# A change to a kernel

A Trainium2 kernel in raw Bass. Each change is traced through the code before it is run; then its result is given, and at the end why.

## The inputs

From the reference program:

~~~python
kernel_name = 'mk_prb_d1_jaxref_r8_0e0523'
~~~

The reference program's inputs, by name, type and shape:

~~~text
L0_attn_x: float32 [32, 256, 128]
L0_attn_Wq: float32 [128, 128]
L0_attn_bq: float32 [128]
L0_attn_Wk: float32 [128, 128]
L0_attn_bk: float32 [128]
L0_attn_Wv: float32 [128, 128]
L0_attn_bv: float32 [128]
L0_attn_Wl: float32 [128, 128]
L0_attn_bl: float32 [128]
L0_attn_Wo: float32 [128, 128]
L0_attn_bo: float32 [128]
L0_ffn_gate_w: float32 [128, 8]
L0_ffn_gate_b: float32 [8]
L0_ffn_w1: float32 [8, 128, 512]
L0_ffn_b1: float32 [8, 512]
L0_ffn_w2: float32 [8, 512, 128]
L0_ffn_b2: float32 [8, 128]
L0_ffn_ln_g: float32 [128]
L0_ffn_ln_b: float32 [128]
~~~

## The kernel

This version passes the check below. Parts that the changes do not touch are left out, as marked.

~~~python
from contextlib import ExitStack
import numpy as np
import concourse.bass as bass
from concourse import mybir
from concourse.alu_op_type import AluOpType as ALU
F32 = mybir.dt.float32
F32R = mybir.dt.float32r
ACT = mybir.ActivationFunctionType
AX = mybir.AxisListType
P = 128
D = 128
SEQ = 256
BLK = 512
T = BLK // P
H = 16
HD = D // H
PL = H // 4
E = 8
FF = 512
FC = FF // P
NCH = E * FC
EPS = 1e-5
TEMP = 0.9
# ... lines 24 to 26 left out
LAG = 8
DVE_CHUNKS = (0, 2, 4, 6)
PSLOTS = 2
UNITS = H
# ... lines 31 to 42 stand in the diff
          ln_g, ln_b, out):
    NB = x.shape[0] * x.shape[1] // BLK
    x_blk = x.rearrange("(b s) (p u) d -> b p s (u d)", s=2, u=2)
    out_blk = out.rearrange("(b s) (p u) d -> b p s (u d)", s=2, u=2)
    with ExitStack() as ctx:
        def sb(name, shape, dt=F32):
            return ctx.enter_context(nc.sbuf_tensor(name, shape, dt))
        def ps(name, shape):
            return ctx.enter_context(nc.psum_tensor(name, shape, F32))
        def sem(name):
            return ctx.enter_context(nc.semaphore(name))
        q_dram = nc.dram_tensor("q_dram", [4, 32, PL, BLK], F32).ap()
        k_dram = nc.dram_tensor("k_dram", [4, 32, PL, BLK], F32).ap()
        m_dram = nc.dram_tensor("m_dram", [4, PL, BLK], F32).ap()
        g_dram = nc.dram_tensor("g_dram", [E, BLK], F32).ap()
        o_dram = nc.dram_tensor("o_dram", [4, 32, PL, BLK], F32).ap()
        w1_hi, w1_lo = sb("w1_hi", [P, NCH, P], F32R), sb("w1_lo", [P, NCH, P], F32R)
        w2_hi, w2_lo = sb("w2_hi", [P, NCH, P], F32R), sb("w2_lo", [P, NCH, P], F32R)
        wq_hi, wq_lo = sb("wq_hi", [P, D], F32R), sb("wq_lo", [P, D], F32R)
        wk_hi, wk_lo = sb("wk_hi", [P, D], F32R), sb("wk_lo", [P, D], F32R)
        wv_hi, wv_lo = sb("wv_hi", [P, D], F32R), sb("wv_lo", [P, D], F32R)
        gw_hi, gw_lo = sb("gw_hi", [P, E], F32R), sb("gw_lo", [P, E], F32R)
# ... lines 65 to 73 left out
        ident = sb("ident", [P, P])
        gw_raw = sb("gw_raw", [P, E])
        before = sb("before", [P, E, E])
        pause = sb("pause", [P, 1])
        half = sb("half", [P, T])
# ... lines 79 to 85 stand in the diff
        mx = sb("mx", [P, T, H])
        mT = sb("mT", [H, BLK], F32R)
        prob = sb("prob", [P, PSLOTS, 2, BLK])
# ... lines 89 to 94 stand in the diff
        gT = sb("gT", [E, BLK])
        G = sb("G", [P, E, BLK])
        h = sb("h", [P, HRING, BLK])
        h_hi, h_lo = sb("h_hi", [P, RING, BLK], F32R), sb("h_lo", [P, RING, BLK], F32R)
# ... lines 99 to 102 left out
        up_ps = ps("up_ps", [P, 2, BLK])
        y_ps = ps("y_ps", [P, 2, BLK])
        s_ps = ps("s_ps", [P, 2, 2, BLK])
        a_ps, b_ps = y_ps[:, 0, :], y_ps[:, 1, :]
# ... lines 107 to 117 stand in the diff
        rstd_ready = sem("rstd_ready")
        xn_ready = sem("xn_ready")
        xres_ready = sem("xres_ready")
        xT_ps_ready = sem("xT_ps_ready")
        xT_step = sem("xT_step")
        qkvg_ps = sem("qkvg_ps")
        strips_set = sem("strips_set")
        strips_stored = sem("strips_stored")
        qk_split = sem("qk_split")
        v_ready = sem("v_ready")
        z_step = sem("z_step")
        keep_step = sem("keep_step")
        qk_stored = sem("qk_stored")
# ... lines 131 to 134 left out
        mT_ready = sem("mT_ready")
        m_stored = sem("m_stored")
        m_loaded = sem("m_loaded")
        exp_done = sem("exp_done")
        av_done = sem("av_done")
        o_out = sem("o_out")
# ... lines 141 to 144 left out
        base_ready = sem("base_ready")
        gexp_ready = sem("gexp_ready")
        gate_step = sem("gate_step")
        gT_ps_ready = sem("gT_ps_ready")
# ... lines 149 to 155 stand in the diff
        split_step = sem("split_step")
        down_done = sem("down_done")
        acc_step = sem("acc_step")
        accT_ps_ready = sem("accT_ps_ready")
        ln2_step = sem("ln2_step")
        rstd2_ready = sem("rstd2_ready")
        fin_step = sem("fin_step")
        out_done = sem("out_done")
        W_SMALL = 16 * 18
        LN1, LN2, ZST, KEEP, GST, NORM = 3, 4, 3, 6, 4, 2
        ACC = 2 * E
        def unit(n):
            return n // 4, n % 2 * 2, n // 2 % 2
        def gelus(b, n):
            return b * (2 * NCH - len(DVE_CHUNKS)) + 2 * (n + 1) - sum(m <= n for m in DVE_CHUNKS)
        def lows(b, n):
            return b * (NCH - len(DVE_CHUNKS)) + n + 1 - sum(m <= n for m in DVE_CHUNKS)
        def split_of(b, n):
# ... lines 174 to 179 stand in the diff
        w2_v = w2.rearrange("e (c p) d -> p (e c) d", p=P)
        halves = [w1_v[:, 0:4, :], w1_v[:, 4:8, :], w2_v[:, 0:16, :], w2_v[:, 16:32, :]]
        block = ctx.enter_context(nc.Block())
        @block.sync
        def _(sp):
            sp.dma_start(x_sb[:, :, :].rearrange("p (s u) d -> p s (u d)", s=2), x_blk[0]).then_inc(x_in, 16)
# ... lines 186 to 191 left out
            def store_qk():
                for dram, t, src in ((q_dram, q_hl, (0, 0, 1)), (k_dram, k_hl, (0, 1, 0))):
                    for c in range(3):
                        sp.dma_start(dram[:, 8 * c:8 * c + 8, :, :].rearrange("j r g n -> (r g) j n"),
                                     t[:, src[c], :].bitcast(F32)).then_inc(qk_stored, 16)
            def load_qk():
                for side, planes in enumerate((slice(0, PL // 2), slice(PL // 2, PL))):
                    for strips, dram in ((Qs, q_dram), (Ks, k_dram)):
                        sp.dma_start(strips[:, planes, :].bitcast(F32),
                                     dram[:, :, planes, :].rearrange("j r g n -> (j r) g n")).then_inc(qk_loaded[side], 16)
            def store_o(planes):
# ... lines 203 to 232 stand in the diff
                    sp.wait_ge(qk_split, w_split)
                    store_qk()
                sp.wait_ge(o_out, w_olast)
                store_o(slice(PL // 2, PL))
                sp.wait_ge(o_stored, w_o2)
                sp.dma_start(num[:, :], o_dram[:, 0:8, :, :].rearrange("j r g n -> (r g) j n")).then_inc(o_loaded, 16)
                sp.dma_start(den[:, :], o_dram[:, 8:16, :, :].rearrange("j r g n -> (r g) j n")).then_inc(o_loaded, 16)
                if not last:
                    sp.wait_ge(qk_stored, w_qks)
                    sp.wait_ge(scores_ready, w_scores)
                    load_qk()
            sp.wait_ge(qk_split, 4)
            store_qk()
            sp.wait_ge(qk_stored, 96)
            sp.wait_ge(strips_stored, 128)
            load_qk()
            block_moves(0, x_blk[1], first=True)
            with sp.Fori(0, NB - 2) as i:
                block_moves(i + 1, x_blk[2:NB][i])
            block_moves(NB - 1, x_blk[NB - 1], last=True)
        @block.gpsimd
        def _(pool):
            nc.gpsimd.memset(ident[:, :], 0.0)
            nc.gpsimd.memset(before[:, :, :], 1.0)
            nc.gpsimd.memset(half[:, :], -0.5).then_inc(const_ready, 1)
            pool.wait_ge(const_ready, 1)
            nc.gpsimd.affine_select(out=ident[:, :], in_=ident[:, :], compare_op=ALU.not_equal, fill=1.0,
                                    base=0, pattern=[[-1, P]], channel_multiplier=1).then_inc(const_ready, 1)
            nc.gpsimd.affine_select(out=before[:, :, :], in_=before[:, :, :], compare_op=ALU.is_gt, fill=0.0,
                                    base=0, pattern=[[1, E], [-1, E]], channel_multiplier=0).then_inc(const_ready, 1)
            pool.wait_ge(const_ready, 3)
            def rstd_of(b):
                pool.wait_ge(ln1_step, b * LN1 + 3)
                nc.gpsimd.tensor_tensor(rstd[:, :], vare[:, :], half[:, :], ALU.pow).then_inc(rstd_ready, 1)
            def residual(b, first):
                if not first:
                    pool.wait_ge(base_ready, b)
                pool.wait_ge(x_in, b * 16 + 16)
                nc.gpsimd.tensor_tensor(xres[:, :, :], x_sb[:, :, :], res_bias[:, :].unsqueeze(1).broadcast_to((P, T, D)),
                                        ALU.add).then_inc(xres_ready, 1)
            def low_part(b, n):
                pool.wait_ge(gelu_done, gelus(b, n))
                if n >= RING:
                    pool.wait_ge(down_done, b * NCH + n - RING + 1)
                nc.gpsimd.tensor_tensor(h_lo[:, n % RING, :], h[:, n % HRING, :], h_hi[:, n % RING, :].bitcast(F32),
                                        ALU.subtract).then_inc(lo_done, 1)
# ... lines 279 to 319 stand in the diff
                             (b2_sb[:, :], b2t), (gb_bc[:, :], gate_b.partition_broadcast(P)),
# ... lines 321 to 326 left out
                    act.dma_start(dram[j, 24:32], Ks[0:8, :, :].bitcast(F32)).then_inc(strips_stored, 16)
# ... lines 328 to 334 stand in the diff
                    act.wait_ge(av_done, b * UNITS + n - PSLOTS + 1)
                nc.scalar.activation(prob[:, n % PSLOTS], s_ps[:, n % 2], ACT.Exp, scale=SCALE).then_inc(exp_done, 1)
            def gelu(b, n, stage_free):
                act.wait_ge(up_done, b * NCH + n + 1)
                if n >= HRING:
                    act.wait_ge(*split_of(b, n - HRING))
                nc.scalar.activation(h[:, n % HRING, :], up_ps[:, n % 2, :], ACT.Gelu, bias=b1_sb[:, n:n + 1]).then_inc(gelu_done, 1)
                if n in DVE_CHUNKS:
                    return
                if n == STAGE + 1:
                    act.wait_ge(*stage_free)
# ... lines 346 to 372 stand in the diff
                count = [0]
# ... lines 374 to 403 left out
            def norm_stats(b, src, st, agg, ve, steps, per):
                for t in range(T):
                    last = nc.vector.bn_stats(st[:, t, :], src(t))
# ... lines 407 to 409 left out
                for t in range(T):
                    last = nc.vector.bn_aggr(agg[:, t, :], st[:, t, :])
# ... lines 412 to 414 left out
            def ln1_stats(b):
                dve.wait_ge(x_in, b * 16 + 16)
                norm_stats(b, lambda t: x_sb[:, t, :], stats, mv, vare, ln1_step, LN1)
            def ln1_apply(b):
                dve.wait_ge(rstd_ready, b + 1)
                for t in range(T):
# ... lines 421 to 452 stand in the diff
                nc.vector.tensor_tensor(cmp_b[:, :, :, :], other, mine, ALU.is_gt).then_inc(keep_step, 1)
                dve.wait_ge(keep_step, b * KEEP + 2)
                nc.vector.tensor_tensor(cmp_a[:, :, :, :].rearrange("p t e f -> p t (e f)"),
                                        cmp_a[:, :, :, :].rearrange("p t e f -> p t (e f)"),
                                        before[:, :, :].rearrange("p e f -> p (e f)").unsqueeze(1).broadcast_to((P, T, E * E)),
                                        ALU.mult).then_inc(keep_step, 1)
                dve.wait_ge(keep_step, b * KEEP + 4)
# ... lines 460 to 467 stand in the diff
                g, j, s = unit(n)
                dve.wait_ge(scores_ready, b * 2 * UNITS + n + 1)
                heads = slice(4 * j + g, 4 * j + g + 5, 4)
                nc.vector.tensor_reduce(mx[:, 2 * s:2 * s + 2, heads].rearrange("p u j -> p j u"),
                                        s_ps[:, n % 2].rearrange("p j (u k) -> p j u k", u=2),
                                        axis=AX.X, op=ALU.max).then_inc(max_done, 1)
            def take_mT(b, first):
                dve.wait_ge(mT_ps_ready, b + 1)
                if not first:
                    dve.wait_ge(m_stored, b * 16)
# ... lines 478 to 483 stand in the diff
                dve.wait_ge(gate_step, b * GST + 2)
                nc.vector.reciprocal(gsum[:, :], gsum[:, :]).then_inc(gate_step, 1)
                dve.wait_ge(gate_step, b * GST + 3)
                nc.vector.tensor_tensor(gate[:, :, :], gexp[:, :, :], gsum[:, :].unsqueeze(2).broadcast_to((P, T, E)),
                                        ALU.mult).then_inc(gate_step, 1)
            def take_gT(b, first):
# ... lines 490 to 496 stand in the diff
                    dve.wait_ge(o_stored, b * 32)
                nc.vector.tensor_copy(o_sb[:, g, :], up_ps[:, g % 2, :]).then_inc(o_out, 1)
            def attn_norm(b):
                dve.wait_ge(o_loaded, b * 32 + 32)
# ... lines 501 to 510 stand in the diff
                if n == STAGE:
                    dve.wait_ge(*stage_free)
                dve.wait_ge(gelu_done, gelus(b, n))
                nc.vector.tensor_copy(h_hi[:, n % RING, :], h[:, n % HRING, :]).then_inc(split_step, 1)
                dve.wait_ge(split_step, split_of(b, n)[1] - 1)
                nc.vector.tensor_tensor(h_lo[:, n % RING, :], h[:, n % HRING, :], h_hi[:, n % RING, :].bitcast(F32),
                                        ALU.subtract).then_inc(split_step, 1)
            def gate_y(b, e):
                if e == 0:
                    dve.wait_ge(g_loaded, b * 16 + 16)
                dve.wait_ge(down_done, b * NCH + FC * (e + 1))
                if e >= 2:
                    dve.wait_ge(acc_step, b * ACC + 2 * e - 1)
                dst = accT[:, :] if e == 0 else y_g[:, :]
                nc.vector.scalar_tensor_tensor(dst, y_ps[:, e % 2, :], b2_sb[:, e:e + 1], G[:, e, :], ALU.add, ALU.mult).then_inc(acc_step, 1)
            def add_y(b, e):
                if e == 0:
                    return
                dve.wait_ge(acc_step, b * ACC + 2 * e)
                nc.vector.tensor_tensor(accT[:, :], accT[:, :], y_g[:, :], ALU.add).then_inc(acc_step, 2 if e == E - 1 else 1)
# ... lines 531 to 610 stand in the diff
                nc.tensor.matmul(dst, w_hi, m_hi, start=first, stop=False)
                nc.tensor.matmul(dst, w_lo, m_hi, start=False, stop=False)
                return nc.tensor.matmul(dst, w_hi, m_lo, start=False, stop=last)
            def setup():
# ... lines 615 to 617 left out
                nc.tensor.transpose(a_ps[:, D:2 * D], xn[:, 2, :], ident[:, :]).then_inc(setup_pe, 1)
                pe.wait_ge(dve_const, 4)
                nc.tensor.matmul(b_ps[:, 0:D], base[:, 1, :], xres[:, 0, :], start=True, stop=True)
                nc.tensor.matmul(b_ps[:, D:2 * D], base[:, 2, :], xn[:, 3, :], start=True, stop=True)
# ... lines 622 to 650 stand in the diff
                if n == 0:
                    pe.wait_ge(qk_loaded[0], b * 32 + 32)
                if n == UNITS // 2:
                    pe.wait_ge(qk_loaded[1], b * 32 + 32)
                if n >= 2:
                    pe.wait_ge(max_done, b * UNITS + n - 1)
                for u in range(2):
                    for d in range(2):
                        rows = slice(32 * (j + d), 32 * (j + d) + 24)
                        last = nc.tensor.matmul(s_ps[:, n % 2, d, u * SEQ:(u + 1) * SEQ],
# ... lines 661 to 663 left out
            def make_mT(b):
                pe.wait_ge(max_done, b * UNITS + UNITS)
                for t in range(T):
                    last = nc.tensor.transpose(mT_ps[:, t * P:(t + 1) * P], mx[:, t, :], ident[:, :])
                last.then_inc(mT_ps_ready, 1)
            def soft_scores(b, n):
# ... lines 670 to 672 left out
                if n >= 2:
                    pe.wait_ge(exp_done, b * UNITS + n - 1)
                for u in range(2):
                    for d in range(2):
                        rows = slice(32 * (j + d), 32 * (j + d) + 25)
                        last = nc.tensor.matmul(s_ps[:, n % 2, d, u * SEQ:(u + 1) * SEQ],
                                                Ks[rows, g, s * SEQ + u * P:s * SEQ + (u + 1) * P],
                                                Qs[rows, g, s * SEQ:(s + 1) * SEQ], start=True, stop=True)
# ... lines 681 to 688 stand in the diff
                for u in range(2):
                    for d in range(2):
                        rows = slice(32 * (j + d), 32 * (j + d) + 2 * HD)
                        last = nc.tensor.matmul(up_ps[rows, g % 2, s * SEQ:(s + 1) * SEQ], V1[:, 2 * s + u, 4 * (j + d) + g, :],
                                                prob[:, n % PSLOTS, d, u * SEQ:(u + 1) * SEQ], start=u == 0, stop=u == 1)
# ... lines 694 to 701 stand in the diff
                pe.wait_ge(*b_ps_used)
                for t in range(T):
# ... lines 704 to 724 stand in the diff
                              first=c == 0, last=c == FC - 1).then_inc(down_done, 1)
            def make_accT(b):
                pe.wait_ge(acc_step, b * ACC + ACC)
# ... lines 728 to 738 stand in the diff
                for n in range(UNITS):
# ... lines 740 to 791 stand in the diff
    from concourse.bass_utils import run_bass_kernel_spmd as _run
    a = {n: np.ascontiguousarray(v) for n, v in inputs.items()}
    chan = np.arange(D).reshape(4, PL, HD).transpose(2, 1, 0).reshape(-1)
# ... lines 795 to 817 left out
~~~

## The check

Each version is built for the chip and then run in the instruction-level simulator with its race detector on. The run must end, and the outputs must be finite and agree with the reference within bounds. A version can fail by a data race, a semaphore race, a deadlock, NaN or inf, wrong values, a read of memory that it has not written, or a refusal by the build. The simulator fills memory that was never written with NaN and refuses most reads of bytes that still belong to an earlier tile. The race detector takes semaphore waits and drains, with what follows from them, as order. Queue order serves between TensorE's matmuls and transposes, except in the row-tile case below; on another engine it does not order a compute instruction's write after an earlier compute instruction's read, whatever the distance. It also counts as data races, when nothing orders them, two engines on one PSUM bank and 32-partition quadrant, reads included; two matmuls from different row tiles of one tiling mode into one bank and quadrant; and two Pool instructions in which different Q7 cores both read or both write the same 16 partitions, the cores being counted from each operand's start partition. A wait on an engine's compute instruction covers its earlier compute instructions. Most reads of SBUF or PSUM bytes last written under another tensor's name are refused, padding included.

## Change 1, to the kernel above

~~~diff
--- before.py
+++ after.py
@@ -31,12 +31,14 @@
 MAX0 = 10
 NORM_AT = 6
 WO_AT = 10
+STORE_AT = 18
 MT_AT = 28
 STAGE = 6
 DOWN_AT = (-1, -1, -1, 0, 1, 2, 3, 4)
-GT_AT = 1
 ACCT_AT = 6
 XT_AT = 8
+LOGIT_AT = 10
+GEXP_AT = 13
 QK_AT = 11
 UP0_AT = 13
 def build(nc, x, wq, bq, wk, bk, wv, bv, wl, wlp, bl, blp, wo, bo, gate_w, gate_b, w1, b1t, w2, b2t,
@@ -79,7 +81,6 @@
         x_sb = sb("x_sb", [P, T, D])
         stats, mv, vare, rstd = sb("stats", [P, T, 6]), sb("mv", [P, T, 2]), sb("vare", [P, T]), sb("rstd", [P, T])
         xn = sb("xn", [P, T, D])
-        xT_next = sb("xT_next", [P, 2, BLK], F32R)
         xT = sb("xT", [P, 2, BLK], F32R)
         Qs, Ks = sb("Qs", [P, PL, BLK], F32R), sb("Ks", [P, PL, BLK], F32R)
         V1 = sb("V1", [P, T, H, 2 * HD])
@@ -89,6 +90,7 @@
         o_sb = sb("o_sb", [P, PL, BLK])
         num, den = sb("num", [P, BLK]), sb("den", [P, BLK])
         xres, base = sb("xres", [P, T, D]), sb("base", [P, T, D])
+        z0 = sb("z0", [P, T, E])
         z, gexp, gate = sb("z", [P, T, E]), sb("gexp", [P, T, E]), sb("gate", [P, T, E])
         keep, gmax, gsum = sb("keep", [P, T, E]), sb("gmax", [P, T]), sb("gsum", [P, T])
         cmp_a, cmp_b = sb("cmp_a", [P, T, E, E]), sb("cmp_b", [P, T, E, E])
@@ -107,11 +109,10 @@
         mT_ps = s_ps[0:H, 0, 0, :]
         w_in = sem("w_in")
         stage_in = [sem("stage_in0"), sem("stage_in1")]
-        stage_used = sem("stage_used")
+        w_ready = [sem(f"w_ready{n}") for n in range(4)]
         small_ready = sem("small_ready")
         const_ready = sem("const_ready")
         dve_const = sem("dve_const")
-        w_hi_done = sem("w_hi_done")
         setup_pe = sem("setup_pe")
         x_in = sem("x_in")
         ln1_step = sem("ln1_step")
@@ -149,7 +150,6 @@
         gT_ready = sem("gT_ready")
         g_stored = sem("g_stored")
         g_loaded = sem("g_loaded")
-        xT_moved = sem("xT_moved")
         up_done = sem("up_done")
         gelu_done = sem("gelu_done")
         lo_done = sem("lo_done")
@@ -174,6 +174,14 @@
             if n in DVE_CHUNKS:
                 return split_step, b * 2 * len(DVE_CHUNKS) + 2 * DVE_CHUNKS.index(n) + 2
             return lo_done, lows(b, n)
+        def split_w(engine, n):
+            stage = G[:, 4 * (n % 2):4 * (n % 2) + 4, :].rearrange("p a (b c) -> p (a b) c", c=P)
+            hi, lo = ((w1_hi, w1_lo), (w2_hi, w2_lo))[n // 2]
+            at = slice(16 * (n % 2), 16 * (n % 2) + 16)
+            engine.wait_ge(stage_in[n % 2], 16 * (n // 2) + 16)
+            engine.tensor_copy(hi[:, at, :], stage).then_inc(w_ready[n], 1)
+            engine.wait_ge(w_ready[n], 1)
+            engine.tensor_tensor(lo[:, at, :], stage, hi[:, at, :].bitcast(F32), ALU.subtract).then_inc(w_ready[n], 1)
         def has_max_unit(n):
             return MAX0 <= n < MAX0 + UNITS
         w1_v = w1.rearrange("e d f -> d e f")
@@ -203,30 +211,24 @@
                 sp.dma_start(o_dram[:, :, planes, :].rearrange("j r g n -> (j r) g n"), o_sb[:, planes, :]).then_inc(o_stored, 16)
             def block_moves(b, x_next, first=False, last=False):
                 s = (lambda v: v) if isinstance(b, int) else sp.snap
-                w_split, w_qks, w_max = s(b * 4 + 8), s(b * 96 + 192), s(b + 1)
-                w_16, w_scores = s(b * 16 + 16), s(b * 2 * UNITS + 2 * UNITS)
+                w_1, w_16, w_split, w_qks = s(b + 1), s(b * 16 + 16), s(b * 4 + 8), s(b * 96 + 192)
                 w_ohalf, w_olast, w_o2 = s(b * 4 + 2), s(b * 4 + 4), s(b * 32 + 32)
-                w_acc, w_up, w_xt = s(b * ACC), s(b * NCH), s(b * 2 + 2)
-                sp.wait_ge(mT_ready, w_max)
-                sp.dma_start(m_dram.rearrange("j g n -> (j g) n"), mT[:, :].bitcast(F32)).then_inc(m_stored, 16)
-                sp.wait_ge(m_stored, w_16)
-                sp.dma_start(Qs[24:P:32, :, :].bitcast(F32), m_dram).then_inc(m_loaded, 16)
-                sp.wait_ge(xn_ready, w_max)
-                sp.wait_ge(xres_ready, w_max)
-                sp.dma_start(x_sb[:, :, :].rearrange("p (s u) d -> p s (u d)", s=2), x_next).then_inc(x_in, 16)
-                if not first:
-                    sp.wait_ge(up_done, w_up)
-                else:
-                    sp.wait_ge(xT_step, w_xt)
-                sp.dma_start(xT[:, :, :].bitcast(F32), xT_next[:, :, :].bitcast(F32)).then_inc(xT_moved, 16)
-                sp.wait_ge(gT_ready, w_max)
+                w_acc, w_scores = s(b * ACC), s(b * 2 * UNITS + 2 * UNITS)
+                sp.wait_ge(gT_ready, w_1)
                 sp.dma_start(g_dram, gT[:, :]).then_inc(g_stored, 16)
                 sp.wait_ge(g_stored, w_16)
                 if not first:
                     sp.wait_ge(acc_step, w_acc)
                 else:
-                    sp.wait_ge(stage_used, 4)
+                    for n in range(4):
+                        sp.wait_ge(w_ready[n], 2)
                 sp.dma_start(G[:, :, :], g_dram.partition_broadcast(P)).then_inc(g_loaded, 16)
+                sp.wait_ge(xres_ready, w_1)
+                sp.dma_start(x_sb[:, :, :].rearrange("p (s u) d -> p s (u d)", s=2), x_next).then_inc(x_in, 16)
+                sp.wait_ge(mT_ready, w_1)
+                sp.dma_start(m_dram.rearrange("j g n -> (j g) n"), mT[:, :].bitcast(F32)).then_inc(m_stored, 16)
+                sp.wait_ge(m_stored, w_16)
+                sp.dma_start(Qs[24:P:32, :, :].bitcast(F32), m_dram).then_inc(m_loaded, 16)
                 sp.wait_ge(o_out, w_ohalf)
                 store_o(slice(0, PL // 2))
                 if not last:
@@ -279,41 +281,33 @@
             def rstd2_of(b):
                 pool.wait_ge(ln2_step, b * LN2 + 3)
                 nc.gpsimd.tensor_tensor(rstd2[:, :], vare2[:, :], half[:, :], ALU.pow).then_inc(rstd2_ready, 1)
-            def result(b):
+            def scale(b):
                 pool.wait_ge(ln2_step, b * LN2 + 4)
                 nc.gpsimd.tensor_tensor(fin[:, :, :], fin[:, :, :], lng_bc[:, :].unsqueeze(1).broadcast_to((P, T, D)),
                                         ALU.mult).then_inc(fin_step, 1)
+            def add_base(b):
+                pool.wait_ge(base_ready, b + 1)
                 pool.wait_ge(fin_step, b * 2 + 1)
                 nc.gpsimd.tensor_tensor(fin[:, :, :], fin[:, :, :], base[:, :, :], ALU.add).then_inc(fin_step, 1)
-            def split_w(n):
-                stage = G[:, 4 * (n % 2):4 * (n % 2) + 4, :].rearrange("p a (b c) -> p (a b) c", c=P)
-                hi, lo = ((w1_hi, w1_lo), (w2_hi, w2_lo))[n // 2]
-                at = slice(16 * (n % 2), 16 * (n % 2) + 16)
-                pool.wait_ge(stage_in[n % 2], 16 * (n // 2) + 16)
-                nc.gpsimd.tensor_copy(hi[:, at, :], stage).then_inc(w_hi_done, 1)
-                pool.wait_ge(w_hi_done, n + 1)
-                nc.gpsimd.tensor_tensor(lo[:, at, :], stage, hi[:, at, :].bitcast(F32), ALU.subtract).then_inc(stage_used, 1)
-            pool.sem_inc(out_done, 16)
-            rstd_of(0)
-            pool.wait_ge(small_ready, 1)
-            residual(0, True)
-            for n in range(4):
-                split_w(n)
-            rstd_of(1)
-            with pool.Fori(0, NB - 1) as i:
+            def turn(b, first):
                 for n in range(NCH):
                     if n not in DVE_CHUNKS:
-                        low_part(i, n)
+                        low_part(b, n)
                     if n == WO_AT + 1:
-                        residual(i + 1, False)
-                rstd_of(i + 2)
-                rstd2_of(i)
-                result(i)
-            for n in range(NCH):
-                if n not in DVE_CHUNKS:
-                    low_part(NB - 1, n)
-            rstd2_of(NB - 1)
-            result(NB - 1)
+                        if not first:
+                            add_base(b - 1)
+                        residual(b, first)
+                rstd_of(b + 1)
+                rstd2_of(b)
+                scale(b)
+            rstd_of(0)
+            for n in (1, 3):
+                split_w(nc.gpsimd, n)
+            pool.wait_ge(small_ready, 1)
+            turn(0, True)
+            with pool.Fori(1, NB) as i:
+                turn(i, False)
+            add_base(NB - 1)
         @block.scalar
         def _(act):
             for dst, src in ((wo_sb[:, :], wo), (gw_raw[:, :], gate_w), (b1_sb[:, :], b1t),
@@ -328,7 +322,7 @@
             act.wait_ge(small_ready, 1)
             def gate_exp(b):
                 act.wait_ge(z_step, b * ZST + 2)
-                nc.scalar.activation(gexp[:, :, :], z[:, :, :], ACT.Exp, scale=1.0 / TEMP).then_inc(gexp_ready, 1)
+                nc.scalar.activation(gexp[:, :, :], z0[:, :, :], ACT.Exp, scale=1.0 / TEMP).then_inc(gexp_ready, 1)
             def softmax_exp(b, n):
                 act.wait_ge(scores_ready, b * 2 * UNITS + UNITS + n + 1)
                 if n >= PSLOTS:
@@ -346,27 +340,28 @@
                 if n >= RING:
                     act.wait_ge(down_done, b * NCH + n - RING + 1)
                 nc.scalar.activation(h_hi[:, n % RING, :], up_ps[:, n % 2, :], ACT.Gelu, bias=b1_sb[:, n:n + 1]).then_inc(gelu_done, 1)
-            def softmax_phase(b):
-                gate_exp(b)
-                for n in range(UNITS):
-                    softmax_exp(b, n)
             def store_out(b):
                 act.wait_ge(fin_step, b * 2 + 2)
                 act.dma_start(out_blk[b], fin[:, :, :].rearrange("p (s u) d -> p s (u d)", s=2)).then_inc(out_done, 16)
+            def turn(b, first):
+                for n in range(NCH):
+                    gelu(b, n, (qk_stored, b * 96 + 96))
+                    if n == STORE_AT and not first:
+                        store_out(b - 1)
+                for n in range(UNITS):
+                    softmax_exp(b, n)
+                    if n == GEXP_AT:
+                        gate_exp(b + 1)
             for n in range(2):
-                act.wait_ge(stage_used, n + 1)
+                act.wait_ge(w_ready[n], 2)
                 act.dma_start(G[:, 4 * n:4 * n + 4, :].rearrange("p a (b c) -> p (a b) c", c=P),
                               halves[2 + n]).then_inc(stage_in[n], 16)
-            softmax_phase(0)
-            with act.Fori(0, NB - 1) as i:
-                for n in range(NCH):
-                    gelu(i, n, (qk_stored, i * 96 + 192))
-                softmax_phase(i + 1)
-                store_out(i)
-            for n in range(NCH):
-                gelu(NB - 1, n, (qk_split, NB * 4 + 4))
+            gate_exp(0)
+            turn(0, True)
+            with act.Fori(1, NB) as i:
+                turn(i, False)
             store_out(NB - 1)
-            act.wait_ge(out_done, 16 * NB + 16)
+            act.wait_ge(out_done, 16 * NB)
         @block.vector
         def _(dve):
             def setup():
@@ -421,32 +416,33 @@
                     last = nc.vector.tensor_scalar(xn[:, t, :], x_sb[:, t, :], mv[:, t, 0:1], rstd[:, t:t + 1],
                                                    ALU.subtract, ALU.mult)
                 last.then_inc(xn_ready, 1)
-            def take_xT(b, first):
+            def take_xT(b):
                 dve.wait_ge(xT_ps_ready, b + 1)
-                if not first:
-                    dve.wait_ge(xT_moved, b * 16)
-                nc.vector.tensor_copy(xT_next[:, 0, :], b_ps).then_inc(xT_step, 1)
+                nc.vector.tensor_copy(xT[:, 0, :], b_ps).then_inc(xT_step, 1)
                 dve.wait_ge(xT_step, b * 2 + 1)
-                nc.vector.tensor_tensor(xT_next[:, 1, :], b_ps, xT_next[:, 0, :].bitcast(F32),
-                                        ALU.subtract).then_inc(xT_step, 1)
+                nc.vector.tensor_tensor(xT[:, 1, :], b_ps, xT[:, 0, :].bitcast(F32), ALU.subtract).then_inc(xT_step, 1)
             def split_qk(b):
                 for m, (ps_, bias, hl) in enumerate(((a_ps, cols[:, 0:1], q_hl), (b_ps, cols[:, 3:4], k_hl))):
-                    dve.wait_ge(qkvg_ps, b * 4 + m + 1)
+                    dve.wait_ge(qkvg_ps, b * 4 + m + 2)
                     nc.vector.tensor_scalar(hl[:, 0, :], ps_, bias, None, ALU.add).then_inc(qk_split, 1)
                     dve.wait_ge(qk_split, b * 4 + 2 * m + 1)
                     nc.vector.scalar_tensor_tensor(hl[:, 1, :], ps_, bias, hl[:, 0, :].bitcast(F32), ALU.add,
                                                    ALU.subtract).then_inc(qk_split, 1)
-            def take_v(b, first):
-                dve.wait_ge(qkvg_ps, b * 4 + 3)
+            def take_v(b):
+                dve.wait_ge(qkvg_ps, b * 4 + 4)
                 nc.vector.tensor_tensor(V1[:, :, :, 0:HD], a_ps.rearrange("p (t h d) -> p t h d", t=T, h=H),
                                         v_bias[:, :].rearrange("p (h d) -> p h d", h=H).unsqueeze(1).broadcast_to((P, T, H, HD)),
                                         ALU.add).then_inc(v_ready, 1)
             def take_logits(b):
-                dve.wait_ge(qkvg_ps, b * 4 + 4)
+                dve.wait_ge(qkvg_ps, b * 4 + 1)
                 nc.vector.tensor_tensor(z[:, :, :], b_ps[:, 0:T * E].rearrange("p (t e) -> p t e", t=T),
                                         gb_bc[:, :].unsqueeze(1).broadcast_to((P, T, E)), ALU.add).then_inc(z_step, 1)
                 dve.wait_ge(z_step, b * ZST + 1)
                 nc.vector.tensor_reduce(gmax[:, :], z[:, :, :], axis=AX.X, op=ALU.max).then_inc(keep_step, 1)
+                dve.wait_ge(keep_step, b * KEEP + 1)
+                nc.vector.tensor_tensor(z0[:, :, :], z[:, :, :], gmax[:, :].unsqueeze(2).broadcast_to((P, T, E)),
+                                        ALU.subtract).then_inc(z_step, 1)
+            def rank(b):
                 mine = z[:, :, :].unsqueeze(3).broadcast_to((P, T, E, E))
                 other = z[:, :, :].unsqueeze(2).broadcast_to((P, T, E, E))
                 nc.vector.tensor_tensor(cmp_a[:, :, :, :], other, mine, ALU.is_equal).then_inc(keep_step, 1)
@@ -460,8 +456,6 @@
                 nc.vector.tensor_tensor(cmp_a[:, :, :, :], cmp_a[:, :, :, :], cmp_b[:, :, :, :], ALU.add).then_inc(keep_step, 1)
                 dve.wait_ge(keep_step, b * KEEP + 5)
                 nc.vector.tensor_reduce(keep[:, :, :], cmp_a[:, :, :, :], axis=AX.X, op=ALU.add).then_inc(keep_step, 1)
-                nc.vector.tensor_tensor(z[:, :, :], z[:, :, :], gmax[:, :].unsqueeze(2).broadcast_to((P, T, E)),
-                                        ALU.subtract).then_inc(z_step, 1)
                 dve.wait_ge(keep_step, b * KEEP + 6)
                 nc.vector.tensor_scalar(keep[:, :, :], keep[:, :, :], 1.5, None, ALU.is_lt).then_inc(z_step, 1)
             def take_max(b, n):
@@ -478,6 +472,7 @@
                 nc.vector.tensor_copy(mT[:, :], mT_ps).then_inc(mT_ready, 1)
             def gates(b):
                 dve.wait_ge(gexp_ready, b + 1)
+                dve.wait_ge(z_step, b * ZST + 3)
                 nc.vector.tensor_tensor(gexp[:, :, :], gexp[:, :, :], keep[:, :, :], ALU.mult).then_inc(gate_step, 1)
                 dve.wait_ge(gate_step, b * GST + 1)
                 nc.vector.tensor_reduce(gsum[:, :], gexp[:, :, :], axis=AX.X, op=ALU.add).then_inc(gate_step, 1)
@@ -490,7 +485,7 @@
                 dve.wait_ge(gT_ps_ready, b + 1)
                 if not first:
                     dve.wait_ge(g_stored, b * 16)
-                nc.vector.tensor_copy(gT[:, :], up_ps[0:E, 1, :]).then_inc(gT_ready, 1)
+                nc.vector.tensor_copy(gT[:, :], b_ps[0:E, :]).then_inc(gT_ready, 1)
             def take_o(b, g, first):
                 dve.wait_ge(av_done, b * UNITS + 4 * g + 4)
                 if g == 0 and not first:
@@ -501,10 +496,10 @@
                 nc.vector.reciprocal(den[:, :], den[:, :]).then_inc(norm_step, 1)
                 dve.wait_ge(norm_step, b * NORM + 1)
                 nc.vector.tensor_tensor(num[:, :], num[:, :], den[:, :], ALU.mult).then_inc(norm_step, 1)
-            def attn_add(b):
+            def attn_add(b, base_used):
                 dve.wait_ge(wo_ps_ready, b + 1)
                 dve.wait_ge(xres_ready, b + 1)
-                dve.wait_ge(lo_done, lows(b, 1))
+                dve.wait_ge(*base_used)
                 nc.vector.tensor_tensor(base[:, :, :], b_ps.rearrange("p (t d) -> p t d", t=T), xres[:, :, :],
                                         ALU.add).then_inc(base_ready, 1)
             def split_h(b, n, stage_free):
@@ -531,80 +526,66 @@
             def ln2_stats(b):
                 dve.wait_ge(accT_ps_ready, b + 1)
                 norm_stats(b, lambda t: a_ps[:, t * D:(t + 1) * D], stats2, mv2, vare2, ln2_step, LN2)
-            def ln2_apply(b):
+            def ln2_apply(b, first):
                 dve.wait_ge(rstd2_ready, b + 1)
-                dve.wait_ge(out_done, b * 16 + 16)
+                if not first:
+                    dve.wait_ge(out_done, b * 16)
                 for t in range(T):
                     last = nc.vector.tensor_scalar(fin[:, t, :], a_ps[:, t * D:(t + 1) * D], mv2[:, t, 0:1],
                                                    rstd2[:, t:t + 1], ALU.subtract, ALU.mult)
                 last.then_inc(ln2_step, 1)
+            def turn(b, first):
+                for n in range(NCH):
+                    if n == 1:
+                        take_v(b)
+                        take_gT(b, first)
+                    if n in DVE_CHUNKS:
+                        split_h(b, n, (qk_stored, b * 96 + 96))
+                    if n == NORM_AT and not first:
+                        attn_norm(b - 1)
+                    if n == WO_AT and not first:
+                        attn_add(b - 1, (lo_done, lows(b, 1)))
+                    if n > LAG and (n - LAG) % FC == 0:
+                        gate_y(b, (n - LAG) // FC - 1)
+                    if has_max_unit(n):
+                        take_max(b, n - MAX0)
+                    if n > LAG and (n - LAG) % FC == 0:
+                        add_y(b, (n - LAG) // FC - 1)
+                    if n == MT_AT:
+                        take_mT(b, first)
+                for e in (E - 3, E - 2):
+                    gate_y(b, e)
+                    add_y(b, e)
+                ln1_stats(b + 1)
+                take_o(b, 0, first)
+                gate_y(b, E - 1)
+                add_y(b, E - 1)
+                ln1_apply(b + 1)
+                ln2_stats(b)
+                take_o(b, 1, first)
+                ln2_apply(b, first)
+                take_xT(b + 1)
+                take_o(b, 2, first)
+                take_logits(b + 1)
+                split_qk(b + 1)
+                take_o(b, 3, first)
+                rank(b + 1)
+                gates(b + 1)
             ln1_stats(0)
+            split_w(nc.vector, 0)
             setup()
             ln1_apply(0)
-            take_xT(0, True)
+            take_xT(0)
+            take_logits(0)
             split_qk(0)
-            take_v(0, True)
-            take_logits(0)
-            for n in range(UNITS):
-                take_max(0, n)
-            take_mT(0, True)
+            rank(0)
             gates(0)
-            take_gT(0, True)
-            ln1_stats(1)
-            ln1_apply(1)
-            take_o(0, 0, True)
-            take_o(0, 1, True)
-            take_xT(1, False)
-            take_o(0, 2, True)
-            split_qk(1)
-            take_o(0, 3, True)
-            with dve.Fori(0, NB - 1) as i:
-                for n in range(NCH):
-                    if n == 1:
-                        take_v(i + 1, False)
-                        take_logits(i + 1)
-                    if n in DVE_CHUNKS:
-                        split_h(i, n, (qk_stored, i * 96 + 192))
-                    if n == NORM_AT:
-                        attn_norm(i)
-                    if n == WO_AT:
-                        attn_add(i)
-                    if n > LAG and (n - LAG) % FC == 0:
-                        gate_y(i, (n - LAG) // FC - 1)
-                    if has_max_unit(n):
-                        take_max(i + 1, n - MAX0)
-                    if n > LAG and (n - LAG) % FC == 0:
-                        add_y(i, (n - LAG) // FC - 1)
-                    if n == MT_AT:
-                        take_mT(i + 1, False)
-                gate_y(i, E - 3)
-                add_y(i, E - 3)
-                gates(i + 1)
-                gate_y(i, E - 2)
-                add_y(i, E - 2)
-                take_gT(i + 1, False)
-                ln1_stats(i + 2)
-                take_o(i + 1, 0, False)
-                gate_y(i, E - 1)
-                add_y(i, E - 1)
-                ln1_apply(i + 2)
-                ln2_stats(i)
-                take_o(i + 1, 1, False)
-                ln2_apply(i)
-                take_xT(i + 2, False)
-                take_o(i + 1, 2, False)
-                split_qk(i + 2)
-                take_o(i + 1, 3, False)
-            last_b = NB - 1
-            for n in DVE_CHUNKS:
-                split_h(last_b, n, (qk_split, NB * 4 + 4))
-            attn_norm(last_b)
-            attn_add(last_b)
-            for e in range(E):
-                gate_y(last_b, e)
-                add_y(last_b, e)
-            ln2_stats(last_b)
-            ln2_apply(last_b)
+            split_w(nc.vector, 2)
+            turn(0, True)
+            with dve.Fori(1, NB) as i:
+                turn(i, False)
+            attn_norm(NB - 1)
+            attn_add(NB - 1, (fin_step, 2 * NB - 1))
         @block.tensor
         def _(pe):
             def split_product(dst, w_hi, w_lo, m_hi, m_lo, first=True, last=True):
@@ -622,29 +603,28 @@
                 nc.tensor.matmul(b_ps[:, 2 * D:3 * D], base[:, 0, :], xn[:, 3, :], start=True, stop=True)
                 nc.tensor.matmul(b_ps[:, 3 * D:3 * D + 1], xres[:, 0, :], cols[:, 1:2], start=True, stop=True).then_inc(setup_pe, 1)
                 pe.wait_ge(small_ready, 1)
-            def make_xT(b, b_ps_used=None):
-                if b_ps_used is not None:
-                    pe.wait_ge(*b_ps_used)
+            def make_xT(b):
                 pe.wait_ge(xn_ready, b + 1)
                 for t in range(T):
                     last = nc.tensor.transpose(b_ps[:, t * P:(t + 1) * P], xn[:, t, :], ident[:, :])
                 last.then_inc(xT_ps_ready, 1)
+            def make_logits(b):
+                pe.wait_ge(xT_step, b * 2 + 2)
+                for t in range(T):
+                    tok = slice(t * P, (t + 1) * P)
+                    last = split_product(b_ps[:, t * E:(t + 1) * E], xT[:, 0, tok], xT[:, 1, tok], gw_hi[:, :], gw_lo[:, :])
+                last.then_inc(qkvg_ps, 1)
             def make_qk(b, a_ps_used=None):
-                pe.wait_ge(xT_step, b * 2 + 2)
                 if a_ps_used is not None:
                     pe.wait_ge(*a_ps_used)
-                split_product(a_ps, wq_hi[:, :], wq_lo[:, :], xT_next[:, 0, :], xT_next[:, 1, :]).then_inc(qkvg_ps, 1)
-                split_product(b_ps, wk_hi[:, :], wk_lo[:, :], xT_next[:, 0, :], xT_next[:, 1, :]).then_inc(qkvg_ps, 1)
-            def make_v_logits(b):
+                split_product(a_ps, wq_hi[:, :], wq_lo[:, :], xT[:, 0, :], xT[:, 1, :]).then_inc(qkvg_ps, 1)
+                pe.wait_ge(z_step, b * ZST + 1)
+                split_product(b_ps, wk_hi[:, :], wk_lo[:, :], xT[:, 0, :], xT[:, 1, :]).then_inc(qkvg_ps, 1)
+            def make_v(b):
                 pe.wait_ge(qk_split, b * 4 + 2)
                 for t in range(T):
                     tok = slice(t * P, (t + 1) * P)
-                    last = split_product(a_ps[:, tok], xT_next[:, 0, tok], xT_next[:, 1, tok], wv_hi[:, :], wv_lo[:, :])
-                last.then_inc(qkvg_ps, 1)
-                pe.wait_ge(qk_split, b * 4 + 4)
-                for t in range(T):
-                    tok = slice(t * P, (t + 1) * P)
-                    last = split_product(b_ps[:, t * E:(t + 1) * E], xT_next[:, 0, tok], xT_next[:, 1, tok], gw_hi[:, :], gw_lo[:, :])
+                    last = split_product(a_ps[:, tok], xT[:, 0, tok], xT[:, 1, tok], wv_hi[:, :], wv_lo[:, :])
                 last.then_inc(qkvg_ps, 1)
             def max_scores(b, n):
                 g, j, s = unit(n)
@@ -681,8 +661,6 @@
                 last.then_inc(scores_ready, 1)
             def weigh(b, n):
                 g, j, s = unit(n)
-                if n == 4:
-                    pe.wait_ge(gT_ready, b + 1)
                 if n % 4 == 0 and g >= 2:
                     pe.wait_ge(o_out, b * PL + g - 1)
                 pe.wait_ge(exp_done, b * UNITS + n + 1)
@@ -694,8 +672,9 @@
                 last.then_inc(av_done, 1)
             def make_gT(b):
                 pe.wait_ge(gate_step, b * GST + 4)
-                for t in range(T):
-                    last = nc.tensor.transpose(up_ps[0:E, 1, t * P:(t + 1) * P], gate[:, t, :], ident[:, :])
+                pe.wait_ge(qk_split, b * 4 + 4)
+                for t in range(T):
+                    last = nc.tensor.transpose(b_ps[0:E, t * P:(t + 1) * P], gate[:, t, :], ident[:, :])
                 last.then_inc(gT_ps_ready, 1)
             def attn_out(b, b_ps_used):
                 pe.wait_ge(norm_step, b * NORM + 2)
@@ -704,21 +683,19 @@
                     last = nc.tensor.matmul(b_ps[:, t * D:(t + 1) * D], num[:, t * P:(t + 1) * P], wo_sb[:, :],
                                             start=True, stop=True)
                 last.then_inc(wo_ps_ready, 1)
-            def up(b, n):
-                if n == 0:
-                    pe.wait_ge(xT_moved, b * 16 + 16)
-                if n < 2:
-                    pe.wait_ge(o_out, b * PL + PL - 1 + n)
-                else:
+            def up(b, n, bank_free=None):
+                if bank_free is not None:
+                    pe.wait_ge(*bank_free)
+                elif n >= 2:
                     pe.wait_ge(gelu_done, gelus(b, n - 2))
                 split_product(up_ps[:, n % 2, :], w1_hi[:, n, :], w1_lo[:, n, :], xT[:, 0, :], xT[:, 1, :]).then_inc(up_done, 1)
-            def down(b, n, a_ps_used=None):
+            def down(b, n, first):
                 e, c = n // FC, n % FC
                 pe.wait_ge(*split_of(b, n))
                 if n == 0:
-                    pe.wait_ge(*a_ps_used)
+                    pe.wait_ge(v_ready, b + 1)
                 if c == 0 and e == 1:
-                    pe.wait_ge(base_ready, b + 1)
+                    pe.wait_ge(*((gT_ready, 1) if first else (base_ready, b)))
                 if c == 0 and e >= 2:
                     pe.wait_ge(acc_step, b * ACC + max(1, 2 * (e - 2)))
                 split_product(y_ps[:, e % 2, :], w2_hi[:, n, :], w2_lo[:, n, :], h_hi[:, n % RING, :], h_lo[:, n % RING, :],
@@ -728,11 +705,30 @@
                 for t in range(T):
                     last = nc.tensor.transpose(a_ps[:, t * D:(t + 1) * D], accT[:, t * P:(t + 1) * P], ident[:, :])
                 last.then_inc(accT_ps_ready, 1)
-            def softmax_phase(b, former=None):
+            def turn(b, first):
                 def deferred(n):
                     for m, at in enumerate(DOWN_AT):
-                        if at == n and former is not None:
-                            down(former, NCH - LAG + m)
+                        if at == n:
+                            down(b, NCH - LAG + m, first)
+                for n in range(NCH):
+                    if first and n == NCH // 2:
+                        pe.wait_ge(w_ready[1], 2)
+                    if n == 1:
+                        up(b, n, None if first else (o_out, b * PL))
+                        make_v(b)
+                        make_gT(b)
+                    elif n > 1:
+                        up(b, n)
+                    if has_max_unit(n):
+                        max_scores(b, n - MAX0)
+                    if first and n in (LAG, LAG + NCH // 2):
+                        pe.wait_ge(w_ready[2 + (n - LAG) // (NCH // 2)], 2)
+                    if n >= LAG:
+                        down(b, n - LAG, first)
+                    if n == WO_AT and not first:
+                        attn_out(b - 1, (gT_ready, b + 1))
+                    if n == MT_AT:
+                        make_mT(b)
                 deferred(-1)
                 soft_scores(b, 0)
                 soft_scores(b, 1)
@@ -740,52 +736,27 @@
                     if n + 2 < UNITS:
                         soft_scores(b, n + 2)
                     weigh(b, n)
-                    if n == GT_AT:
-                        make_gT(b)
                     deferred(n)
-                    if former is not None and n == ACCT_AT:
-                        make_accT(former)
+                    if n == ACCT_AT:
+                        make_accT(b)
                     if n == XT_AT:
-                        make_xT(b + 1, (z_step, 1) if former is None else None)
+                        make_xT(b + 1)
+                    if n == LOGIT_AT:
+                        make_logits(b + 1)
                     if n == QK_AT:
-                        make_qk(b + 1, (v_ready, 1) if former is None else (ln2_step, former * LN2 + LN2))
+                        make_qk(b + 1, (ln2_step, b * LN2 + LN2))
                     if n == UP0_AT:
-                        if former is None:
-                            pe.wait_ge(stage_used, 4)
-                        up(b, 0)
+                        up(b + 1, 0, (o_out, b * PL + PL - 1))
             setup()
             make_xT(0)
+            make_logits(0)
             make_qk(0)
-            make_v_logits(0)
-            for n in range(UNITS):
-                max_scores(0, n)
-            make_mT(0)
-            softmax_phase(0)
-            with pe.Fori(0, NB - 1) as i:
-                for n in range(NCH):
-                    if n > 0:
-                        up(i, n)
-                    if n == 1:
-                        make_v_logits(i + 1)
-                    if has_max_unit(n):
-                        max_scores(i + 1, n - MAX0)
-                    if n >= LAG:
-                        down(i, n - LAG, (v_ready, i + 2))
-                    if n == WO_AT:
-                        attn_out(i, (z_step, i * ZST + ZST + 1))
-                    if n == MT_AT:
-                        make_mT(i + 1)
-                softmax_phase(i + 1, i)
-            for n in range(NCH):
-                if n > 0:
-                    up(NB - 1, n)
-                if n == WO_AT:
-                    attn_out(NB - 1, (qk_split, NB * 4 + 4))
-                if n >= LAG:
-                    down(NB - 1, n - LAG, (qk_split, NB * 4 + 2))
-            for n in range(NCH - LAG, NCH):
-                down(NB - 1, n)
-            make_accT(NB - 1)
+            pe.wait_ge(w_ready[0], 2)
+            up(0, 0)
+            turn(0, True)
+            with pe.Fori(1, NB) as i:
+                turn(i, False)
+            attn_out(NB - 1, (qk_split, NB * 4 + 4))
 def kernel(**inputs):
     import concourse.bacc as _bacc
     from concourse import mybir as _mybir
~~~

### Trace

1. Hunks in order.
- Constants: STORE_AT, LOGIT_AT, GEXP_AT added, GT_AT removed.
- Buffers: `xT_next` dropped, `z0` added (`[P,T,E]`, 128 B); xT is now written by DVE.
- Semaphores: `w_ready[0..3]` replace `stage_used`, `w_hi_done`; `xT_moved` goes.
- `split_w(engine, n)`: halves 0, 2 on DVE, 1, 3 on Pool.
- SP `block_moves`: gate moves first, then x, then maxima; the xT copy goes.
- Pool: `result` becomes `scale` and `add_base`, the latter one turn later.
- ACT: `turn` does GELUs of b, exps of b, `gate_exp(b+1)`; the final out_done target is 16·NB.
- DVE: logits before q/k, gT from b_ps, rank separate.
- PE: `make_logits` before `make_qk`; `make_v`, `make_gT` at n==1; `up(b+1,0)` at softmax n==13.

2. b_ps (bank y_ps[:,1]) order on PE for block b+1: down/gate_y of odd experts, then make_xT, make_logits, make_qk, make_gT, attn_out, down e=1.
- make_xT(b+1) writes b_ps at softmax n=8. The last odd expert is e=7, down chunks 28..31 deferred at n=1..4. Its reader is gate_y(b,7). PE passed make_accT at n=6, which waits acc_step `b*ACC+ACC`, the full count, so gate_y(7) is done.
- make_logits waits xT_step 2b+2 (b+1 form): both DVE reads of b_ps done.
- make_qk's k product waits `z_step, b*ZST + 1`, the logits read.
- make_gT waits `qk_split, b*4 + 4`, both k reads.
- attn_out(b-1) waits `gT_ready, b+1`; down(b, e=1) waits `base_ready, b` (base of b-1). For first, gT_ready 1. These close.

3. a_ps: a_ps gets accT transposes at n=6, read by ln2_stats and ln2_apply.
- make_qk waits ln2_step `b*LN2+LN2`. For b=0: 4, reached by ln2_apply(0). make_v waits `qk_split, b*4+2`: both q reads.
- down(b,0) waits `v_ready, b+1`. make_accT writes a_ps after gate_y(6), covered by acc_step full. Closed.
- Setup: make_qk(0) has no a_ps wait. Setup's a_ps, b_ps reads precede DVE's `ln1_apply(0)`, and make_xT(0) waits xn_ready 1. That DVE semaphore, under the stated rule, covers earlier DVE instructions. setup() uses xn and base; xn is also covered.

4. acc_step count: gate_y 8, add_y e=1..6 one each, e=7 two: 8+6+2=16 = ACC. gate_y(e≥2) waits 2e-1: after gate 0, 1, add 1, the count is 3 at e=2. Closed.

5. up banks. up(b,0) for b≥1 writes up_ps bank 0 at softmax n=13 of b-1, with `o_out, (b-1)*4+3`, so take_o g=2 (bank 0) is done. g=3 uses bank 1, av units 12..15. up(b,1) waits `o_out, b*PL`: all four. up(b,2) waits gelu(b,0).
- Does up(b+1,0) at n=13 deadlock? take_o(b,2) needs av_done 16b+12, met by n=11. DVE before it: take_xT, ln2_apply, all before. PE at n=11 make_qk waits ln2_step, from ln2_apply(b), preceded by take_o(b,1), needing av 8: passed. Good.
- up(b+1,0) follows gelu of b at chunk 30 in bank 0, read long before since weigh already wrote bank 0. weigh(n=0) writes up_ps bank 0 after gelu 30? weigh waits exp_done, issued by ACT after all GELUs on that engine; covers earlier ones. ACT store_out is a DMA. Good.

6. gelu bank 0 across blocks: h slot reuse: gelu(b,n<HRING) has no wait. HRING's value is left out. Readers of the old h (low_part, split_h) of b-1 end with lo_done and split_step; down waits on split_of for each chunk, make_accT follows, and gelu(b,0) waits up_done b*NCH+1, a PE instruction after all downs. Closed; the same covers h_hi and h_lo slots for n<RING (PE reads complete earlier). up_done counts: one per up, 32 a block. Closed.

7. xT readers and writers. take_xT(b+1) writes xT at softmax n=8 of b; readers are make_logits(b), make_qk(b), up(b,·), make_v(b), all before make_xT(b+1) on PE, whose xT_ps_ready covers them. up(b+1,0) reads xT without a wait of its own: make_logits(b+1) waited xT_step. up(0,0) likewise. Closed.

8. qkvg_ps order: logits 4b+1, q 4b+2, k 4b+3, v 4b+4. DVE waits: take_logits +1, split_qk m=0 gives +2, m=1 +3, take_v +4. They agree.

9. z_step and keep_step. z_step: logits add 3b+1, z0 3b+2, keep 3b+3. keep_step: gmax 1, is_equal, is_gt, mult, add, reduce: 6.
- Does `gate_exp` waiting z_step 2 hold z0? Yes, the second increment is z0's.
- mult waits keep_step +2; the count 2 is is_equal. The +4 and +5 waits follow. Order is in-queue DVE; increments come from one engine in order.
- z rewrite by take_logits(b+1): z readers in rank(b) were reads on the same DVE. Does a wait order them? DVE's gates waits z_step 3b+3, later than rank's reads. gmax rewrite: z0(b) read it; the same wait covers it. cmp_a, cmp_b: rank(b) done by keep wait 6.
- z0 rewrite against ACT's gate_exp(b) read: gates(b) waits gexp_ready. Closed.
- keep rewritten in rank(b+1): gates(b) read it at gate_step 1, waited. gexp rewritten by gate_exp(b+1): gates(b) last reads it at gate_step 4. ACT must be ordered after: gate_exp(b+1) waits z_step for b+1, from DVE after gates(b); covers earlier. gate rewritten by gates(b+1), read by make_gT(b): DVE take_gT(b) waited gT_ps_ready. Closed.

10. gate_exp(b+1) at ACT n==13, after softmax_exp(13). Deadlock question: take_logits(b+1) follows take_o(b,2) (av 12) and needs make_logits (PE n=10). PE reaches n=10 without exp 14 and beyond (exp n+2 runs on ACT with n ≤ 13; soft_scores(12) issues at n=10 waits exp_done 11). Closed. split_qk(b+1) follows: its k needs z_step, fine. PE at n=13: soft_scores(15) waits exp_done 14, which is softmax_exp(13), before gate_exp. Good.

11. Out-of-range block NB. turn(NB-1) does make_xT(NB), ln1_stats(NB), take_xT(NB). x_in for NB: block_moves(NB-1) loads x_blk[NB-1], x_in = 16(NB+1). ln1_stats(NB) waits NB·16+16. Good. Strips for NB are not loaded, and max_scores(NB) is not run. gates(NB) completes with gexp_ready NB+1. In the end, attn_out(NB-1) waits `qk_split, NB*4+4`, produced by split_qk(NB): (NB·4)+4. Good. SP, in all but the last block: `sp.wait_ge(qk_split, w_split)` with w_split = 4b+8 matches split_qk(b+1).

12. x_sb reload: SP waits only xres_ready b+1; the removed xn_ready wait. Readers of x_sb block b: ln1_stats(b), ln1_apply(b) on DVE, residual(b) on Pool. residual(b) runs after low_part up to n=11, which waits gelu_done for block b, which follows up(b), xT, ln1_apply. For b=0 n=11 likewise. gelu_done → up_done → xT_step → xn. And low_part(11) waits precede residual on Pool. Closed. residual(b) waits add_base(b-1), which waits base_ready b, after which xres was read. Closed.

13. Cycle question for SP: g moves first wait gT_ready(b), then G against acc_step b·ACC, then xres, mT (n=28), then o. DVE gate_y(b,0) at n=12 waits g_loaded b·16+16; SP in block_moves(b) needs previous block_moves finished: its tail waits `scores_ready, b*32+32` (block b-1 form), after PE's soft_scores(15) at n=13, `o_out`, o_stored, then load_qk; none needs block b. attn_norm(b-1) at n=6 waits o_loaded. Fine. max_scores at n=10 needs qk_loaded. Block 0: G load waits all w_ready 2; ACT's w2 loads wait w_ready[0], [1]; DVE splits 0, setup, 2; Pool 1, 3. DVE split_w(0) before setup waits stage_in only. Pool rstd_of(0) waits ln1_step 3, then splits. Fine.
- take_mT(b) after gate_y/add_y(4) at n=28: gate_y(4) waits down 20, issued at n=27. PE make_mT at n=28 needs max_done, DVE's take_max(25). DVE gate_y(2) at n=20 waits down chunk 11 (PE n=19), which needs max_done at n-10-1, provided. Down e=4 (PE n=24) waits acc_step max(1,4)=4: gate 2 (DVE n=20), before take_max(10). PE max_scores(14) at n=24 waits max_done 13. Closed.

14. store_out(b-1) on ACT at n==18 waits fin_step 2b, i.e. add_base(b-1) on Pool after low_part(11), base_ready b at DVE n=10. gelu 12..18 before it need up_done, h slots and down_done. attn_add waits `lo_done, lows(b,1)` : setup's old reason is base's reader add_base(b-2)... base(b-1) overwrites base(b-2), read by add_base(b-2) on Pool in turn b-1, before lows(b,1). Closed. Final: wait fin_step 2NB-1 = scale(NB-1), after add_base(NB-2). Closed. ln2_apply(b) writes fin after out_done 16b: stores 0..b-1. Deadlock? store b-1 is early in turn b. vare2, stats reuse: closed by chain.
- fin_step: scale 2b+1, add 2b+2; scale(b) increments only after add_base(b-1). Good.

15. rstd_of(b+1) before rstd2_of(b) on Pool: ln1_stats(b+1) precedes gate_y(7), ln2. But low_part all done first. Closed. ln1_stats(b+1) rewrites vare, read by rstd_of(b): DVE waited rstd_ready. rstd rewritten by rstd_of(b+1), read by ln1_apply(b): Pool waits ln1_step later than it. xn rewritten by ln1_apply(b+1): PE read in make_xT(b), DVE waited xT_ps_ready. mv the same-engine read by ln1_apply(b), xn_ready only: take_xT's wait on xT_ps_ready, after PE's xn_ready wait, orders it.

16. V1 writes: take_v(b) against PE weigh(b-1) reads: qkvg_ps v comes after on PE. q_hl, k_hl: split_qk(b+1) writes while store_qk(b) reads from SP; split_h(b, STAGE=6) waits `qk_stored, b*96+96`. That is block b's stores, before split_qk(b+1). SP store_qk for block b precedes block_moves(b). Closed. ACT gelu STAGE+1 waits the same. Strip stores: dram q rewritten by store_qk(b+1) after load_qk(b) reads: SP waits qk_split, whose chain includes max_scores after qk_loaded. Closed.

17. gT: take_gT(b) writes after g_stored 16b; gT_ps read. make_gT at PE n=1 needs gates(b), done by DVE's prior turn after take_o 3; for block 0 gate_exp(0) leads. G reload at block b waits acc_step b·ACC: gate_y(b-1) done. mT: m_stored 16b. Q row 24 write for b: readers soft_scores(b-1) lie before mT_ready(b). soft_scores waits m_loaded in omitted lines.

18. make_gT placement: PE's gelu_done/up: up(b,1), then make_v waits qk_split. DVE take_v at n=1 comes after split_h(b,0), needing gelu(0) and up(b,0): done earlier. Block 0: up(0,1) with bank_free None and n=1: PE's first use of the bank, no wait of its own. up(0,16+) waits w_ready[1]. down(0) waits w_ready[2], [3]; DVE split_w(2) precedes its turn. split_w's stage G is F32; hi writes are F32R. On Pool the two engines write different halves. Stage reuse: ACT waits w_ready[n] 2 before overwriting, stage_in 32 for n=2,3. Closed. `engine.tensor_copy` on nc.vector/nc.gpsimd is legal in SBUF.

19. out_done with no initial increment: ln2_apply(0) skips; end 16·NB. Balanced. Riskiest new access is x_sb reload on xres_ready alone, closed by step 12's chain. A further candidate is Qs row 24 or the omitted lines, which are not judged. The first candidate for a failure is none found; the forecast is that the version passes.

Verdict before the run: it passes the check (chance of passing: 77 in 100).

### Result

The version passed the check.

## Why change 1 passed

A near version failed with a data race:

~~~text
RaceCondition: Single-core race (core 0)
READ(keep) without proper synchronization with prior op WRITE(keep) which is DVE instruction #47, but this READ is only synchronized with DVE instructions through #46.
Prior Instruction I-1241 : DVE TensorScalarPtr wait:S[keep_step]>=6 out=[dt.float32@keep_set:[[32, 128], [1, 32]]] in=[dt.float32@keep_set:[[32, 128], [1, 32]], 1.5] op0=AluOpType.is_lt reverse0=False op1=AluOpType.bypass reverse1=False apply_transpose=False is_tensor_scalar_addr=False is_scalar_tensor_tensor=False is_tensor_tensor_scan=False negate_second_output=False  update:S[z_step]++1
[cut]
~~~

From that version to this one (the hunks that bear on the fault; 5 others are left out):

~~~diff
--- before.py
+++ after.py
@@ -474,4 +473,5 @@
             def gates(b):
                 dve.wait_ge(gexp_ready, b + 1)
+                dve.wait_ge(z_step, b * ZST + 3)
                 nc.vector.tensor_tensor(gexp[:, :, :], gexp[:, :, :], keep[:, :, :], ALU.mult).then_inc(gate_step, 1)
                 dve.wait_ge(gate_step, b * GST + 1)
~~~

The tightest spot is DVE's read of `keep`. `rank(b)` ends with the `is_lt` write of `keep`, which increments `z_step` to 3b+3, and `gates(b)` now follows directly. Queue order alone is not enough: the VectorE page says the DRAIN does not make a same-engine read-after-write safe, and off TensorE the checker counts only waits and drains, with what follows from them. `dve.wait_ge(z_step, b * ZST + 3)` names exactly that increment.

The near version lacks the line. Its message names the write, the `TensorScalarPtr` with `op0=AluOpType.is_lt` that updates `z_step`, as instruction #47, with the read synchronised only through #46. The reader is likely the multiply by `keep` in `gates`. `gexp_ready` cannot cover the write, because `gate_exp` waits only for `z_step` 3b+2, which is the `z0` subtraction.

The kernel before the change had no such line either. There `take_mT` stood before `gates`: its wait on `mT_ps_ready` reached back through `make_mT` to `max_done`, which DVE increments after the `keep` write. Moving `gates` behind `rank` removed that chain, and the new wait replaces it.

On a chip. No chip run of this version is shown, and a pass in the simulator leaves that open.

The trace in hindsight. The forecast was right. Step 9 holds the deciding wait, "gates waits z_step 3b+3", but uses it for rewrites of `z` and `gmax`. It checks later rewrites of `keep`, and never the first read after the `is_lt` write, which is where the near version failed.

Two details are false. Step 13's "DVE's take_max(25)" should be unit 15, taken at n = 25, since MAX0 is 10. Step 18's "down(0) waits w_ready[2], [3]" should be `w_ready[2]` at n = 8; `w_ready[3]` is awaited at n = 24, before chunk 16. Neither changes the outcome.

Step 17 leans on left-out lines for `soft_scores` and `m_loaded`, and step 6 leaves HRING open; the pass settles both for the simulator.

To carry over. When a reordering moves a consumer next to its producer on the Vector engine, list which cross-engine round trip used to order the pair, and check that a wait now names the producer's own increment, or a later one that covers it, rather than an earlier one, or that an explicit drain stands between.
